# A change to a kernel

A Trainium2 kernel in Tile. Each change is traced through the code before it is run; then its result is given, and at the end why.

## The inputs

From the reference program:

~~~python
kernel_name = 'mk_gnn_ffn_d4_gnn_r8_af9ec4'
~~~

The reference program's inputs, by name, type and shape:

~~~text
x: float32 [384, 512]
src: int32 [6144]
dst: int32 [6144]
L0_gnn_Wv: float32 [512, 512]
L0_gnn_bv: float32 [512]
L0_gnn_Ww: float32 [1024, 1024]
L0_gnn_bw: float32 [1024]
L0_gnn_Wa: float32 [128, 1]
L0_gnn_ba: float32 [1]
L0_gnn_gamma: float32 [512]
L0_gnn_beta: float32 [512]
L1_gnn_W0: float32 [512, 512]
L1_gnn_b0: float32 [512]
L1_gnn_W1: float32 [512, 512]
L1_gnn_b1: float32 [512]
L1_gnn_W2: float32 [512, 512]
L1_gnn_b2: float32 [512]
L1_gnn_gn_weight: float32 [512]
L1_gnn_gn_bias: float32 [512]
L1_gnn_gn_mean_scale: float32 [512]
L1_ffn_w_up: float32 [256, 512]
L1_ffn_w_down: float32 [512, 256]
L2_gnn_W: float32 [512, 512]
L2_gnn_b: float32 [512]
L2_ffn_w_gating: float32 [512, 6]
L2_ffn_gamma: float32 [512]
L2_ffn_w1: float32 [6, 512, 256]
L2_ffn_w2: float32 [6, 256, 512]
L3_gnn_W_self: float32 [512, 512]
L3_gnn_W_neigh: float32 [512, 512]
L3_gnn_bias: float32 [512]
L3_gnn_gamma: float32 [512]
L3_gnn_beta: float32 [512]
L3_ffn_gate_w: float32 [64, 512]
L3_ffn_gate_b: float32 [64]
L3_ffn_w1: float32 [64, 512, 256]
L3_ffn_w3: float32 [64, 512, 256]
L3_ffn_w2: float32 [64, 256, 512]
~~~

## The kernel

This version passes the check below. Parts that the changes do not touch are left out, as marked.

~~~python
from contextlib import ExitStack
import concourse.bass as bass
import concourse.tile as tile
from concourse import mybir
from concourse._compat import with_exitstack
F32 = mybir.dt.float32
BF16 = mybir.dt.bfloat16
I32 = mybir.dt.int32
AF = mybir.ActivationFunctionType
OP = mybir.AluOpType
AX = mybir.AxisListType
P = 128
N = 384
NT = N // P
D = 512
KC = D // P
E = 6144
EC = E // P
H0 = 8
HD0 = D // H0
EW = 2 * D
LN_EPS = 1e-5
# ... lines 23 to 28 stand in the diff
        self.tiles, self.taken = [], 0
    def take(self, n=1):
        first, self.taken = self.taken, self.taken + n
        while len(self.tiles) < min(len(self.loads), first + self.slots):
            self.tiles.append(self.loads[len(self.tiles)]())
        got = self.tiles[first:first + n]
        return got if n > 1 else got[0]
@with_exitstack
def gnn_ffn_kernel(ctx: ExitStack, tc: tile.TileContext, a, out: bass.AP):
    nc = tc.nc
    V, S, G, T = nc.vector, nc.scalar, nc.gpsimd, nc.tensor
    const = ctx.enter_context(tc.tile_pool(name="const", bufs=1))
    wpool = ctx.enter_context(tc.tile_pool(name="weights", bufs=W_BUFS))
    act = ctx.enter_context(tc.tile_pool(name="act", bufs=2))
    rows = ctx.enter_context(tc.tile_pool(name="rows", bufs=3))
    sm = ctx.enter_context(tc.tile_pool(name="small", bufs=3))
    dram = ctx.enter_context(tc.tile_pool(name="dram", bufs=1, space=bass.MemoryType.DRAM))
    ps = ctx.enter_context(tc.tile_pool(name="ps", bufs=3, space=bass.MemoryType.PSUM))
    pt = ctx.enter_context(tc.tile_pool(name="pt", bufs=2, space=bass.MemoryType.PSUM))
    flip = [0]
    def evacuate(dst, src):
        flip[0] ^= 1
        if flip[0]:
            V.tensor_copy(dst, src)
        else:
            S.copy(dst, src)
    x = const.tile([P, NT, D], F32, name="x")
    nc.sync.dma_start(x, a["x"].rearrange("(t p) d -> p t d", p=P))
    srci = const.tile([P, EC], I32, name="srci")
    dsti = const.tile([P, EC], I32, name="dsti")
    nc.scalar.dma_start(srci, a["src"].rearrange("(p c) -> p c", c=EC))
    nc.scalar.dma_start(dsti, a["dst"].rearrange("(p c) -> p c", c=EC))
    def load_kn(src, k, n):
        def load():
            w = wpool.tile([P, 4 * D], F32, name="w8")
            v = w.rearrange("p (k n) -> p k n", k=k)
            nc.sync.dma_start(v, src.rearrange("(k p) n -> p k n", p=P))
            return v
        return load
    def load_pair(src1, src2):
        def load():
            w = wpool.tile([P, 4 * D], F32, name="w8")
            for i, s in enumerate((src1, src2)):
                k = s.shape[0] // P
                nc.sync.dma_start(w[:, i * 2 * D:(i + 1) * 2 * D].rearrange("p (k n) -> p k n", k=k),
# ... lines 74 to 79 stand in the diff
        [load_kn(a["L0_gnn_Wv"], KC, D)]
        + [load_kn(a["L0_gnn_Ww"][i * 2 * P:(i + 1) * 2 * P, :], 2, EW) for i in range(4)]
        + [load_kn(a[f"L1_gnn_W{i}"], KC, D) for i in range(3)]
        + [load_pair(a["L1_ffn_w_upT"], a["L1_ffn_w_downT"])]
# ... lines 84 to 90 stand in the diff
        r = (pool or rows).tile([P, n], F32, name="row" if pool is None else "row_" + name)
        nc.scalar.dma_start(r, bass.AP(tensor=v.tensor, offset=v.offset, ap=[[0, P], [1, n]]))
        return r
    jp = const.tile([P, P], I32, name="jp")
    G.iota(jp, pattern=[[1, P]], base=0, channel_multiplier=-1)
    ident = const.tile([P, P], F32, name="ident")
    V.tensor_scalar(ident, jp, 0.0, None, op0=OP.is_equal)
    identb = const.tile([P, P], BF16, name="identb")
    V.tensor_scalar(identb, jp, 0.0, None, op0=OP.is_equal)
    before = const.tile([P, P], F32, name="before")
    V.tensor_scalar(before, jp, 0.0, None, op0=OP.is_lt)
    nodes = const.tile([P, N], F32, name="nodes")
    G.iota(nodes, pattern=[[1, N]], base=0, channel_multiplier=0, allow_small_or_imprecise_dtypes=True)
    spare = const.tile([P, 1], F32, name="spare")
    G.iota(spare, pattern=[[0, 1]], base=N * N, channel_multiplier=1, allow_small_or_imprecise_dtypes=True)
    down16 = const.tile([P, 16], F32, name="down16")
    G.iota(down16, pattern=[[-1, 16]], base=16, channel_multiplier=0, allow_small_or_imprecise_dtypes=True)
    up16 = const.tile([P, 16], F32, name="up16")
    G.iota(up16, pattern=[[1, 16]], base=0, channel_multiplier=0, allow_small_or_imprecise_dtypes=True)
# ... lines 110 to 119 stand in the diff
        S.activation(dst, src, AF.Sqrt, bias=bias, scale=scale)
        V.reciprocal(dst, dst)
    def layernorm(src, dst=None):
        if dst is None:
            dst = act.tile([P, NT, D], F32, name="xn")
        st = sm.tile([P, NT, 6], F32, name="st")
        mv = sm.tile([P, NT, 2], F32, name="mv")
        for t in range(NT):
            V.bn_stats(st[:, t, :], src[:, t, :])
            V.bn_aggr(mv[:, t, :], st[:, t, :])
        rs = sm.tile([P, NT], F32, name="rs")
        rsqrt(rs, mv[:, :, 1], bias=eps)
        for t in range(NT):
            V.tensor_scalar(dst[:, t, :], src[:, t, :], mv[:, t, 0:1], rs[:, t:t + 1],
                            op0=OP.subtract, op1=OP.mult)
        return dst
    def transposed(src, kc=KC, dt=F32, pool=act):
        xT = pool.tile([P, kc, N], dt, name="xT")
        for k in range(kc):
            p = pt.tile([P, N], dt, name="tp")
            for t in range(NT):
                T.transpose(p[:, t * P:(t + 1) * P], src[:, t, k * P:(k + 1) * P],
                            ident if dt == F32 else identb)
            evacuate(xT[:, k, :], p)
        return xT
    def project(p, xT, t, w, kc=KC, start=True, stop=True):
        for k in range(kc):
            T.matmul(p, lhsT=xT[:, k, t * P:(t + 1) * P], rhs=w(k), start=start and k == 0,
                     stop=stop and k == kc - 1)
    def bc(v, shape, axis):
        return v.unsqueeze(axis).to_broadcast(shape)
    xn = layernorm(x)
    xT = transposed(xn)
    res = xn
    graph = ctx.enter_context(tc.tile_pool(name="graph", bufs=1))
# ... lines 155 to 159 left out
    qd = dram.tile([N, EW], F32, name="qd")
    mat = dram.tile([N * N + P, H0], F32, name="mat")
    attention = ExitStack()
    att = attention.enter_context(tc.tile_pool(name="att", bufs=1))
    vals = att.tile([P, NT, D], F32, name="vals")
    with ExitStack() as s1:
        ep = s1.enter_context(tc.tile_pool(name="edge", bufs=3))
        one = s1.enter_context(tc.tile_pool(name="one", bufs=1))
        fill = one.tile([P, 1152], F32, name="fill")
        G.memset(fill, NEG)
        reps = N * N * H0 // (P * 1152)
        nc.scalar.dma_start(
            mat[:N * N, :].rearrange("(p r f) h -> p r (f h)", p=P, r=reps),
            bc(fill, [P, reps, 1152], 1))
        srcf = one.tile([P, EC], F32, name="srcf")
        dstf = one.tile([P, EC], F32, name="dstf")
        V.tensor_copy(srcf, srci)
        V.tensor_copy(dstf, dsti)
        V.scalar_tensor_tensor(key, srcf, float(N), dstf, op0=OP.mult, op1=OP.add)
        wv, *ww = stream.take(5)
        bw = row("L0_gnn_bw", EW, one)
        for part, dst in ((0, pd), (1, qd)):
            for t in range(NT):
                sb = ep.tile([P, EW], F32, name="gp")
                for h in range(2):
                    p = ps.tile([P, D], F32, name="mm")
                    project(p, xT, t, lambda k: ww[2 * part + k // 2][:, k % 2, h * D:(h + 1) * D])
                    if part == 0:
                        evacuate(sb[:, h * D:(h + 1) * D], p)
                    else:
                        V.tensor_add(sb[:, h * D:(h + 1) * D], p, bw[:, h * D:(h + 1) * D])
                nc.scalar.dma_start(dst[t * P:(t + 1) * P, :], sb)
        dup = one.tile([P, EC], F32, name="dup")
        for c in range(0, EC, 4):
            p = pt.tile([P, 4, P], F32, name="tp")
# ... lines 195 to 201 stand in the diff
        V.tensor_scalar(dup, dup, 1.0, None, op0=OP.min)
        away = one.tile([P, EC], F32, name="away")
        V.tensor_scalar(away, key, -1.0, spare, op0=OP.mult, op1=OP.add)
        V.tensor_mul(away, away, dup)
        V.tensor_add(kidx, key, away)
        wa = row("L0_gnn_Wa", 2 * HD0, one)
        ba = row("L0_gnn_ba", 1, one)
        bv = row("L0_gnn_bv")
        for t in range(NT):
            p = ps.tile([P, D], F32, name="mm")
            project(p, xT, t, lambda k: wv[:, k, :])
            V.tensor_add(vals[:, t, :], p, bv)
        with tc.tile_pool(name="pa", bufs=1, space=bass.MemoryType.PSUM) as pa:
            pc = [pa.tile([P, N], F32, name=f"pc{t}") for t in range(NT)]
            pdeg = ps.tile([P, N], F32, name="mm")
            for c in range(EC):
                gp = ep.tile([P, EW], F32, name="gp")
                gq = ep.tile([P, EW], F32, name="gq")
                G.indirect_dma_start(out=gp, out_offset=None, in_=pd,
                                     in_offset=bass.IndirectOffsetOnAxis(ap=srci[:, c:c + 1], axis=0))
                G.indirect_dma_start(out=gq, out_offset=None, in_=qd,
                                     in_offset=bass.IndirectOffsetOnAxis(ap=dsti[:, c:c + 1], axis=0))
                os_ = ep.tile([P, N], BF16, name="os")
                od = ep.tile([P, N], BF16, name="od")
                V.tensor_scalar(os_, nodes, srcf[:, c:c + 1], None, op0=OP.is_equal)
                V.tensor_scalar(od, nodes, dstf[:, c:c + 1], None, op0=OP.is_equal)
                for t in range(NT):
                    T.matmul(pc[t], lhsT=os_[:, t * P:(t + 1) * P], rhs=od, start=c == 0, stop=c == EC - 1)
                T.matmul(pdeg, lhsT=onesb, rhs=od, start=c == 0, stop=c == EC - 1)
                V.tensor_add(gp, gp, gq)
                V.scalar_tensor_tensor(gp, gp, 0.01, gp, op0=OP.mult, op1=OP.max)
                g3 = gp.rearrange("p (h k) -> p h k", h=H0)
                V.tensor_mul(g3, g3, bc(wa, [P, H0, 2 * HD0], 1))
                w8 = ep.tile([P, H0], F32, name="w8")
                V.tensor_reduce(w8, g3, AX.X, OP.add)
# ... lines 237 to 242 left out
    ps2 = ctx.enter_context(tc.tile_pool(name="ps2", bufs=3, space=bass.MemoryType.PSUM))
    with ExitStack() as s2:
        mp = s2.enter_context(tc.tile_pool(name="mp", bufs=2))
        y = act.tile([P, NT, D], F32, name="y", bufs=1)
        for t in range(NT):
            m = mp.tile([P, N, H0], F32, name="m")
            nc.scalar.dma_start(m, mat[t * P * N:(t + 1) * P * N, :].rearrange("(p j) h -> p j h", j=N))
            mx = sm.tile([P, H0], F32, name="mx")
            V.tensor_reduce(mx, m.rearrange("p j h -> p h j"), AX.X, OP.max)
            V.tensor_scalar(mx, mx, NEG / 10, -1.0, op0=OP.max, op1=OP.mult)
            ex = mp.tile([P, H0, N], F32, name="ex")
            den = sm.tile([P, H0], F32, name="den")
            for h in range(H0):
                S.activation(ex[:, h, :], m[:, :, h], AF.Exp, bias=mx[:, h:h + 1], accum_out=den[:, h:h + 1])
            V.tensor_scalar(den, den, 1e-30, None, op0=OP.max)
            V.reciprocal(den, den)
            py = ps2.tile([P, D], F32, name="acc")
            for h in range(H0):
                p = pt.tile([P, NT, P], F32, name="tp")
                for j in range(NT):
                    T.transpose(p[:, j, :], ex[:, h, j * P:(j + 1) * P], ident)
                et = mp.tile([P, NT, P], F32, name="et", bufs=3)
                evacuate(et, p)
                for j in range(NT):
                    T.matmul(py[:, h * HD0:(h + 1) * HD0], lhsT=et[:, j, :],
                             rhs=vals[:, j, h * HD0:(h + 1) * HD0], start=j == 0, stop=j == NT - 1)
            V.tensor_mul(y[:, t, :].rearrange("p (h d) -> p h d", h=H0),
                         py.rearrange("p (h d) -> p h d", h=H0), bc(den, [P, H0, HD0], 2))
        lo = att.tile([P, NT, D], F32, name="lo")
        V.tensor_scalar(lo, y, 0.0, None, op0=OP.min)
        S.activation(lo, lo, AF.Exp)
        V.scalar_tensor_tensor(y, y, 0.0, res, op0=OP.max, op1=OP.add)
        V.scalar_tensor_tensor(y, lo, -1.0, y, op0=OP.add, op1=OP.add)
        layernorm(y, lo)
        gamma, beta = row("L0_gnn_gamma"), row("L0_gnn_beta")
        V.tensor_mul(lo, lo, bc(gamma, [P, NT, D], 1))
# ... lines 279 to 284 stand in the diff
    for t in range(NT):
        V.tensor_mul(hot[:, t], hot[:, t], bc(down16, [P, 3, 16], 1))
    top = sm.tile([P, NT, 3], F32, name="top")
    V.tensor_reduce(top, hot, AX.X, OP.max)
    some = sm.tile([P, NT, 3], F32, name="some")
    V.tensor_scalar(some, top, 0.5, None, op0=OP.is_gt)
    V.tensor_scalar(top, top, -1.0, 16.0, op0=OP.mult, op1=OP.add)
    V.tensor_mul(top, top, some)
    ival = sm.tile([P, NT], I32, name="ival")
    V.scalar_tensor_tensor(ival, top[:, :, 1], 16.0, top[:, :, 0], op0=OP.mult, op1=OP.add)
    isa = sm.tile([P, NT], I32, name="isa")
    V.tensor_copy(isa, top[:, :, 2])
    sh = sm.tile([P, NT, 2], I32, name="sh")
    V.tensor_tensor(sh[:, :, 0], ival, isa, op=OP.logical_shift_left)
    V.tensor_scalar(sh[:, :, 0], sh[:, :, 0], 255, None, op0=OP.bitwise_and)
    V.tensor_tensor(sh[:, :, 1], ival, isa, op=OP.logical_shift_right)
    ops = sm.tile([P, NT, 2], F32, name="ops")
    V.tensor_scalar(ops, xn[:, :, 39:41], 0.5, None, op0=OP.is_gt)
    left = sm.tile([P, NT], F32, name="left")
    V.tensor_mul(left, ops[:, :, 0], ops[:, :, 1])
    V.tensor_sub(ops[:, :, 1], ops[:, :, 1], left)
    V.tensor_scalar(left, xn[:, :, 0], 0.5, None, op0=OP.is_gt)
    V.tensor_mul(ops, ops, bc(left, [P, NT, 2], 2))
    shf = sm.tile([P, NT, 2], F32, name="shf")
    V.tensor_copy(shf, sh)
    V.tensor_mul(shf, shf, ops)
    ires = sm.tile([P, NT], I32, name="ires")
    V.tensor_add(ires, shf[:, :, 0], shf[:, :, 1])
    inib = sm.tile([P, NT, 2], I32, name="inib")
    V.tensor_scalar(inib[:, :, 0], ires, 15, None, op0=OP.bitwise_and)
    V.tensor_scalar(inib[:, :, 1], ires, 4, None, op0=OP.logical_shift_right)
    nib = sm.tile([P, NT, 2], F32, name="nib")
    V.tensor_copy(nib, inib)
    V.tensor_add(left, ops[:, :, 0], ops[:, :, 1])
    V.tensor_scalar(left, left, 2.0, None, op0=OP.mult)
# ... lines 320 to 327 left out
    V.tensor_scalar(dinv, din, 1.0, None, op0=OP.add)
    rsqrt(dinv, dinv)
    dcol = graph.tile([P, NT], F32, name="dcol")
    for t in range(NT):
        p = pt.tile([P, P], F32, name="tp")
        T.transpose(p, dinv[:, t * P:(t + 1) * P], ident)
        V.tensor_copy(dcol[:, t:t + 1], p[:, 0:1])
    A1 = graph.tile([P, NT, N], F32, name="A1")
    SN = graph.tile([P, NT, N], F32, name="SN")
    for t in range(NT):
        V.tensor_copy(A1[:, t, :], AT[:, t, :])
        V.tensor_add(A1[:, t, t * P:(t + 1) * P], A1[:, t, t * P:(t + 1) * P], ident)
        V.scalar_tensor_tensor(SN[:, t, :], A1[:, t, :], dcol[:, t:t + 1], dinv, op0=OP.mult, op1=OP.mult)
    dis = graph.tile([P, NT], F32, name="dis")
    V.tensor_reduce(dis, A1, AX.X, OP.add)
    rsqrt(dis, dis)
    rdeg = graph.tile([P, N], F32, name="rdeg")
    V.tensor_scalar(rdeg, din, 1.0, None, op0=OP.max)
# ... lines 346 to 348 left out
    xn = layernorm(x)
    hT = transposed(xn)
    cols = const.tile([P, 6, KC], F32, name="cols")
    nc.scalar.dma_start(cols, a["L1_gnn_cols"])
    for i in range(3):
        w = stream.take()
        xw = act.tile([P, NT, D], F32, name="y", bufs=1)
        for t in range(NT):
            p = ps.tile([P, D], F32, name="mm")
            project(p, hT, t, lambda k: w[:, k, :])
            evacuate(xw[:, t, :], p)
        hT = act.tile([P, KC, N], F32, name="xT")
        mean = sm.tile([P, KC], F32, name="mean")
        var = sm.tile([P, KC], F32, name="var")
        for f in range(KC):
            p = ps2.tile([P, N], F32, name="acc")
            for s in range(NT):
                T.matmul(p, lhsT=xw[:, s, f * P:(f + 1) * P], rhs=SN[:, s, :], start=s == 0, stop=s == NT - 1)
            S.activation(hT[:, f, :], p, AF.Relu, bias=cols[:, i, f:f + 1], accum_out=mean[:, f:f + 1])
# ... lines 368 to 374 stand in the diff
        for f in range(KC):
            V.tensor_scalar(hT[:, f, :], hT[:, f, :], var[:, f:f + 1], cols[:, 4, f:f + 1],
                            op0=OP.mult, op1=OP.add)
    for t in range(NT):
        p = pt.tile([P, D], F32, name="tp")
        for f in range(KC):
            T.transpose(p[:, f * P:(f + 1) * P], hT[:, f, t * P:(t + 1) * P], ident)
        V.tensor_add(x[:, t, :], x[:, t, :], p)
    quant = ExitStack()
    qp = quant.enter_context(tc.tile_pool(name="quant", bufs=1))
    def round_(dst, src, scale, low, high):
        r = qp.tile(list(src.shape), F32, name="rnd")
        V.tensor_scalar(r, src, scale, high, op0=OP.mult, op1=OP.min)
        V.tensor_scalar(r, r, low, MAGIC, op0=OP.max, op1=OP.add)
        V.tensor_scalar(dst, r, MAGIC, None, op0=OP.subtract)
    w = stream.take()
    wscale = sm.tile([P, 2], F32, name="wscale")
    for i in range(2):
        V.tensor_reduce(wscale[:, i:i + 1], w[:, i * 2 * D:(i + 1) * 2 * D], AX.X, OP.add,
                        apply_absolute_value=True)
    p = ps.tile([P, 2], F32, name="mm")
    T.matmul(p, lhsT=ones, rhs=wscale, start=True, stop=True)
    V.tensor_scalar(wscale, p, 1.0 / (2 * D * P), 1e-5, op0=OP.mult, op1=OP.max)
    winv = sm.tile([P, 2], F32, name="winv")
# ... lines 399 to 402 left out
    upq = wq[:, :2 * D].rearrange("p (k n) -> p k n", k=KC)
    downq = wq[:, 2 * D:].rearrange("p (k n) -> p k n", k=2)
    F1 = 2 * P
    def quantized(src, n, i):
        big = sm.tile([P, NT], F32, name="big")
        V.tensor_reduce(big, src, AX.X, OP.max, apply_absolute_value=True)
        V.tensor_scalar(big, big, 1e-5, None, op0=OP.max)
        scale = sm.tile([P, NT], F32, name="scale")
        V.reciprocal(scale, big)
        V.tensor_scalar(scale, scale, 127.0, None, op0=OP.mult)
        q = qp.tile([P, NT, n], BF16, name="q")
        for t in range(NT):
            round_(q[:, t, :], src[:, t, :], scale[:, t:t + 1], -128.0, 127.0)
        V.tensor_scalar(big, big, wscale[:, i:i + 1], 1.0 / 127.0, op0=OP.mult, op1=OP.mult)
        return q, big
    xn = layernorm(x)
    q, scale = quantized(xn, D, 0)
    qT = transposed(q, KC, BF16, qp)
    h1 = qp.tile([P, NT, F1], F32, name="h1")
    for t in range(NT):
        p = ps.tile([P, F1], F32, name="mm")
        project(p, qT, t, lambda k: upq[:, k, :])
        V.tensor_scalar(h1[:, t, :], p, scale[:, t:t + 1], 0.0, op0=OP.mult, op1=OP.max)
# ... lines 426 to 428 left out
    for t in range(NT):
        p = ps.tile([P, D], F32, name="mm")
        project(p, qT, t, lambda k: downq[:, k, :], kc=2)
        V.scalar_tensor_tensor(x[:, t, :], p, scale[:, t:t + 1], x[:, t, :], op0=OP.mult, op1=OP.add)
    quant.close()
    xn = layernorm(x)
    xT = transposed(xn)
    w = stream.take()
    b = row("L2_gnn_b")
    g = act.tile([P, NT, D], F32, name="y", bufs=1)
    for t in range(NT):
        p = ps.tile([P, D], F32, name="mm")
        project(p, xT, t, lambda k: w[:, k, :])
        V.tensor_add(g[:, t, :], p, b)
        V.tensor_scalar(g[:, t, :], g[:, t, :], dis[:, t:t + 1], None, op0=OP.mult)
    for t in range(NT):
# ... lines 445 to 458 stand in the diff
                for k in range(KC):
                    T.matmul(p, lhsT=gate[:, k, c], rhs=xT[:, k, :], start=k == 0, stop=k == KC - 1)
                S.activation(hid[:, m, :], p, func)
                if value is not None:
                    p = ps.tile([P, N], F32, name="mm")
                    for k in range(KC):
                        T.matmul(p, lhsT=value[:, k, c], rhs=xT[:, k, :], start=k == 0, stop=k == KC - 1)
                    V.tensor_mul(hid[:, m, :], hid[:, m, :], p)
            return hid, w2
        def output(e, hid, w2):
            for t in range(NT):
                p = ps2.tile([P, D], F32, name="acc")
# ... lines 471 to 483 stand in the diff
    nc.scalar.dma_start(wg, a["L2_ffn_w_gating"].rearrange("(k p) e -> p k e", p=P))
    pr = sm.tile([P, NT, E2], F32, name="pr")
    for t in range(NT):
        p = ps.tile([P, E2], F32, name="mm")
        project(p, xT, t, lambda k: wg[:, k, :])
        V.tensor_copy(pr[:, t, :], p)
    g1 = sm.tile([P, NT], F32, name="g1")
    g2 = sm.tile([P, NT], F32, name="g2")
    sh6 = [P, NT, E2]
    V.tensor_reduce(g1, pr, AX.X, OP.max)
    V.tensor_sub(pr, pr, bc(g1, sh6, 2))
    S.activation(pr, pr, AF.Exp)
    V.tensor_reduce(g1, pr, AX.X, OP.add)
    V.reciprocal(g1, g1)
    V.tensor_mul(pr, pr, bc(g1, sh6, 2))
    V.tensor_reduce(g1, pr, AX.X, OP.max)
    comb = const.tile(sh6, F32, name="comb")
    V.tensor_tensor(comb, pr, bc(g1, sh6, 2), op=OP.is_equal)
    V.tensor_mul(comb, comb, bc(down16[:, :E2], sh6, 1))
    V.tensor_reduce(g2, comb, AX.X, OP.max)
    V.tensor_tensor(comb, comb, bc(g2, sh6, 2), op=OP.is_equal)
    rest = sm.tile(sh6, F32, name="rest")
    V.tensor_mul(rest, pr, comb)
    V.tensor_sub(rest, pr, rest)
    V.tensor_reduce(g2, rest, AX.X, OP.max)
    V.scalar_tensor_tensor(g2, g1, 1e-9, g2, op0=OP.add, op1=OP.add)
    V.reciprocal(g2, g2)
    V.tensor_mul(g1, g1, g2)
    V.tensor_mul(comb, comb, bc(g1, sh6, 2))
    xn = layernorm(xn)
    gamma = row("L2_ffn_gamma")
    V.tensor_mul(xn, xn, bc(gamma, [P, NT, D], 1))
    xT = transposed(xn)
    def load_l2():
        w = stream.take()
        return (w[:, :2 * D].rearrange("p (k n) -> p k n", k=KC), None,
                w[:, 2 * D:].rearrange("p (k n) -> p k n", k=2))
    experts(xT, load_l2, E2, AF.Gelu, lambda t, e: comb[:, t, e:e + 1])
    xn = layernorm(x)
    xT = transposed(xn)
    ws, wn = stream.take(2)
    hn = act.tile([P, NT, D], F32, name="y", bufs=1)
    for t in range(NT):
# ... lines 527 to 533 stand in the diff
        project(p, xT, t, lambda k: ws[:, k, :], stop=False)
        for s in range(NT):
            T.matmul(p, lhsT=AT[:, s, t * P:(t + 1) * P], rhs=hn[:, s, :], start=False, stop=s == NT - 1)
        V.tensor_add(h[:, t, :], p, b)
    layernorm(h, hn)
    gamma, beta = row("L3_gnn_gamma"), row("L3_gnn_beta")
    V.tensor_mul(hn, hn, bc(gamma, [P, NT, D], 1))
    V.tensor_add(hn, hn, bc(beta, [P, NT, D], 1))
# ... lines 542 to 547 stand in the diff
    NG = 8
    GE = E3 // NG
    score = moe.tile([P, NT, E3], F32, name="score", bufs=1)
    pick = moe.tile([P, NT, E3], F32, name="pick", bufs=1)
    for t in range(NT):
        p = ps.tile([P, E3], F32, name="mm")
        project(p, xT, t, lambda k: gw[:, k, :])
        S.activation(score[:, t, :], p, AF.Sigmoid)
        V.tensor_add(pick[:, t, :], score[:, t, :], gb)
    best = sm.tile([P, NT, NG, 8], F32, name="best", bufs=1)
    for t in range(NT):
        for g in range(NG):
            V.max(best[:, t, g, :], pick[:, t, g * GE:(g + 1) * GE])
    gs = sm.tile([P, NT, NG], F32, name="gs")
    V.tensor_add(gs, best[:, :, :, 0], best[:, :, :, 1])
    for t in range(NT):
        sh8 = [P, NG, NG]
        gt = sm.tile(sh8, F32, name="gt")
        eq = sm.tile(sh8, F32, name="eq")
        V.tensor_tensor(gt, bc(gs[:, t, :], sh8, 1), bc(gs[:, t, :], sh8, 2), op=OP.is_gt)
        V.tensor_tensor(eq, bc(gs[:, t, :], sh8, 1), bc(gs[:, t, :], sh8, 2), op=OP.is_equal)
        V.tensor_mul(eq, eq, first8)
        V.tensor_add(gt, gt, eq)
        rank = sm.tile([P, NG], F32, name="rank")
        V.tensor_reduce(rank, gt, AX.X, OP.add)
        V.tensor_scalar(rank, rank, 3.5, None, op0=OP.is_lt)
        pk = pick[:, t, :].rearrange("p (g e) -> p g e", g=NG)
        V.tensor_mul(pk, pk, bc(rank, [P, NG, GE], 2))
        V.tensor_scalar(rank, rank, 1.0, -NEG, op0=OP.subtract, op1=OP.mult)
        V.tensor_add(pk, pk, bc(rank, [P, NG, GE], 2))
        v8 = sm.tile([P, 8], F32, name="v8")
        V.max(v8, pick[:, t, :])
# ... lines 580 to 604 stand in the diff
    d = {k: np.asarray(v) for k, v in inputs.items()}
    for name in ("L1_ffn_w_up", "L1_ffn_w_down", "L2_gnn_W", "L3_gnn_W_self", "L3_gnn_W_neigh", "L3_ffn_gate_w"):
        d[name + "T"] = d.pop(name).T
    d["L0_gnn_Wa"] = d["L0_gnn_Wa"].reshape(-1)
    cols = [d.pop("L1_gnn_" + n) for n in ("b0", "b1", "b2", "gn_weight", "gn_bias", "gn_mean_scale")]
    d["L1_gnn_cols"] = np.stack([c.reshape(KC, P).T for c in cols], axis=1)
    return {k: np.ascontiguousarray(v) for k, v in d.items()}
def kernel(**inputs):
    import concourse.bacc as _bacc
    from concourse.bass_utils import run_bass_kernel_spmd as _run
    nc = _bacc.Bacc("TRN2", target_bir_lowering=False, num_devices=1)
    arrays, args = {}, {}
    for name, v in _laid_out(inputs).items():
        arrays[f"in_{name}_dram"] = v
# ... lines 619 to 624 left out
~~~

## The check

Each version is built for the chip and then run in the instruction-level simulator with its race detector on. The run must end, and the outputs must be finite and agree with the reference within bounds. A version can fail by a data race, a semaphore race, a deadlock, NaN or inf, wrong values, a read of memory that it has not written, or a refusal by the build. The simulator fills memory that was never written with NaN and refuses most reads of bytes that still belong to an earlier tile. Tile gives a tile its slot at its first write; tiles of one tag take their slots in the order in which the code first writes them, while other ready work may be reordered; a deadlock over slots is found when the kernel is built. The race detector takes semaphore waits and drains, with what follows from them, as order. Queue order serves between TensorE's matmuls and transposes, except in the row-tile case below; on another engine it does not order a compute instruction's write after an earlier compute instruction's read, whatever the distance. It also counts as data races, when nothing orders them, two engines on one PSUM bank and 32-partition quadrant, reads included; two matmuls from different row tiles of one tiling mode into one bank and quadrant; and two Pool instructions in which different Q7 cores both read or both write the same 16 partitions, the cores being counted from each operand's start partition. A wait on an engine's compute instruction covers its earlier compute instructions. Most reads of SBUF or PSUM bytes last written under another tensor's name are refused, padding included.

## Change 1, to the kernel above

~~~diff
--- before.py
+++ after.py
@@ -23,6 +23,20 @@
 MAGIC = 12582912.0
 NEG = -1.0e30
 W_BUFS = 7
+STATIC = 7
+SINGLES = 14
+HALF = P // 2
+FAR = 1.0e6
+AHEAD = 4
+BLOCKS = [(r,) for r in range(STATIC)]
+_twos = [(r, r + 1) for r in range(SINGLES, 64, 2)]
+for _r in range(STATIC, SINGLES):
+    BLOCKS += _twos[:3] + [(_r,)]
+    _twos = _twos[3:]
+BLOCKS += _twos
+GROUPS = [[(r,) for r in range(STATIC)], [(r,) for r in range(STATIC, SINGLES)]]
+_twos = [(r, r + 1) for r in range(SINGLES, 64, 2)]
+GROUPS += [_twos[i:i + 5] for i in range(0, len(_twos), 5)]
 class WeightStream:
     def __init__(self, loads, slots):
         self.loads, self.slots = loads, slots
@@ -74,6 +88,18 @@
                                   s.rearrange("(k p) n -> p k n", p=P))
             return w
         return load
+    late, order = [], []
+    def load_expert(r):
+        def load():
+            e = r if r < STATIC else nc.values_load(order[0][0:1, r:r + 1], engines=[mybir.EngineType.SP],
+                                                    min_val=0, max_val=E3 - 1)
+            w = wpool.tile([P, 2, KC, 2 * P], F32, name="w8")
+            for i, n in enumerate(("L3_ffn_w1", "L3_ffn_w3")):
+                nc.sync.dma_start(w[:, i], a[n][bass.ds(e, 1)].rearrange("o (p k) n -> p (o k) n", p=P))
+            w2 = late[0].tile([P, 2, D], F32, name="w4")
+            nc.sync.dma_start(w2, a["L3_ffn_w2"][bass.ds(e, 1)].rearrange("o (p k) n -> p (o k) n", p=P))
+            return w, w2
+        return load
     E2 = a["L2_ffn_w1"].shape[0]
     E3 = a["L3_ffn_w1"].shape[0]
     stream = WeightStream(
@@ -84,7 +110,7 @@
         + [load_kn(a["L2_gnn_WT"], KC, D)]
         + [load_pair(a["L2_ffn_w1"][e], a["L2_ffn_w2"][e]) for e in range(E2)]
         + [load_kn(a["L3_gnn_W_selfT"], KC, D), load_kn(a["L3_gnn_W_neighT"], KC, D)]
-        + [load_pair(a["L3_ffn_w1"][e], a["L3_ffn_w3"][e]) for e in range(E3)],
+        + [load_expert(r) for b in BLOCKS for r in b],
         W_BUFS)
     def row(name, n=D, pool=None):
         v = a[name]
@@ -110,10 +136,24 @@
     first8 = const.tile([P, 8, 8], F32, name="first8")
     G.iota(first8, pattern=[[-1, 8], [1, 8]], base=0, channel_multiplier=0, allow_small_or_imprecise_dtypes=True)
     V.tensor_scalar(first8, first8, 0.0, None, op0=OP.is_lt)
+    trib = const.tile([P, P], BF16, name="trib")
+    V.tensor_scalar(trib, jp, 0.0, None, op0=OP.is_gt)
+    slots = const.tile([P, P], F32, name="slots")
+    G.iota(slots, pattern=[[1, P]], base=1, channel_multiplier=0, allow_small_or_imprecise_dtypes=True)
+    lane = const.tile([P, 1], F32, name="lane")
+    G.iota(lane, pattern=[[0, 1]], base=1, channel_multiplier=1, allow_small_or_imprecise_dtypes=True)
     onesb = const.tile([P, P], BF16, name="onesb")
     V.memset(onesb, 1.0)
     ones = const.tile([P, P], F32, name="ones")
     V.memset(ones, 1.0)
+    first_row = const.tile([64, 64], F32, name="first_row")
+    V.tensor_scalar(first_row, nodes[:64, :64], -1.0, float(STATIC), op0=OP.mult, op1=OP.add)
+    V.tensor_scalar(first_row, first_row, 0.0, 1000.0, op0=OP.max, op1=OP.mult)
+    first_col = const.tile([64, 1], F32, name="first_col")
+    V.tensor_scalar(first_col, lane[:64, :], -1.0, float(STATIC + 1), op0=OP.mult, op1=OP.add)
+    V.tensor_scalar(first_col, first_col, 0.0, 1000.0, op0=OP.max, op1=OP.mult)
+    eid = const.tile([64, 1], F32, name="eid")
+    V.tensor_scalar(eid, lane[:64, :], -1.0, None, op0=OP.add)
     eps = const.tile([P, 1], F32, name="eps")
     V.memset(eps, LN_EPS)
     def rsqrt(dst, src, bias=0.0, scale=1.0):
@@ -195,7 +235,7 @@
             for i in range(4):
                 T.transpose(p[:, i, :], key[:, c + i:c + i + 1].to_broadcast([P, P]), ident)
             for i in range(4):
-                j = sm.tile([P, P], F32, name="junk")
+                j = sm.tile([P, P], F32, name="junk", bufs=2)
                 V.scalar_tensor_tensor(j, p[:, i, :], key[:, c + i:c + i + 1], before,
                                        op0=OP.is_equal, op1=OP.mult,
                                        accum_out=dup[:, c + i:c + i + 1])
@@ -279,6 +319,7 @@
         V.tensor_add(lo, lo, bc(beta, [P, NT, D], 1))
         V.tensor_add(x, x, lo)
     attention.close()
+    late.append(ctx.enter_context(tc.tile_pool(name="late", bufs=7)))
     xn = layernorm(x)
     hot = sm.tile([P, NT, 3, 16], F32, name="hot")
     V.tensor_scalar(hot, xn[:, :, 64:112].rearrange("p t (f k) -> p t f k", f=3), 0.5, None, op0=OP.is_gt)
@@ -368,7 +409,7 @@
         V.scalar_tensor_tensor(mean, mean, 1.0 / N, cols[:, 5, :], op0=OP.mult, op1=OP.mult)
         for f in range(KC):
             V.tensor_scalar(hT[:, f, :], hT[:, f, :], mean[:, f:f + 1], None, op0=OP.subtract)
-            j = sm.tile([P, N], F32, name="sq")
+            j = sm.tile([P, N], F32, name="sq", bufs=2)
             S.activation(j, hT[:, f, :], AF.Square, accum_out=var[:, f:f + 1])
         rsqrt(var, var, bias=eps, scale=1.0 / N)
         V.tensor_mul(var, var, cols[:, 3, :])
@@ -445,14 +486,14 @@
         p = ps2.tile([P, D], F32, name="acc")
         for s in range(NT):
             T.matmul(p, lhsT=A1[:, s, t * P:(t + 1) * P], rhs=g[:, s, :], start=s == 0, stop=s == NT - 1)
-        r = sm.tile([P, D], F32, name="r512")
+        r = sm.tile([P, D], F32, name="r512", bufs=2)
         S.activation(r, p, AF.Relu, scale=dis[:, t:t + 1])
         V.tensor_add(x[:, t, :], x[:, t, :], r)
     moe = ctx.enter_context(tc.tile_pool(name="moe", bufs=2))
     def experts(xT, load, count, func, weight):
         def hidden(e):
             gate, value, w2 = load()
-            hid = moe.tile([P, 2, N], F32, name="hid")
+            hid = hp.tile([P, 2, N], F32, name="hid")
             for m in range(2):
                 c = slice(m * P, (m + 1) * P)
                 p = ps.tile([P, N], F32, name="mm")
@@ -471,13 +512,19 @@
                 for m in range(2):
                     T.matmul(p, lhsT=hid[:, m, t * P:(t + 1) * P], rhs=w2[:, m, :], start=m == 0, stop=m == 1)
                 V.scalar_tensor_tensor(x[:, t, :], p, weight(t, e), x[:, t, :], op0=OP.mult, op1=OP.add)
-        waiting = None
-        for e in range(count):
-            h = hidden(e)
-            if waiting is not None:
-                output(e - 1, *waiting)
-            waiting = h
-        output(count - 1, *waiting)
+        with tc.tile_pool(name="hidden", bufs=2) as hp:
+            waiting = None
+            for e in range(count):
+                h = hidden(e)
+                if waiting is not None:
+                    output(e - 1, *waiting)
+                waiting = h
+            output(count - 1, *waiting)
+    rows_of = [moe.tile([P, D], F32, name=f"xg{i}", bufs=1) for i in range(AHEAD)]
+    for r in rows_of:
+        G.memset(r, 0.0)
+    parts = dram.tile([8 * N, D], F32, name="parts")
+    nc.gpsimd.dma_start(parts.rearrange("(p r) d -> p r d", p=P), bc(rows_of[0], [P, 8 * N // P, D], 1))
     xn = layernorm(x)
     xT = transposed(xn)
     wg = const.tile([P, KC, E2], F32, name="wg")
@@ -527,7 +574,7 @@
         p = ps.tile([P, D], F32, name="mm")
         project(p, xT, t, lambda k: wn[:, k, :])
         evacuate(hn[:, t, :], p)
-    h = moe.tile([P, NT, D], F32, name="h", bufs=1)
+    h = act.tile([P, NT, D], F32, name="xn")
     b = row("L3_gnn_bias")
     for t in range(NT):
         p = ps2.tile([P, D], F32, name="acc")
@@ -542,6 +589,8 @@
     V.tensor_add(x, x, hn)
     xn = layernorm(x)
     xT = transposed(xn)
+    xnd = dram.tile([N, D], F32, name="xnd")
+    nc.scalar.dma_start(xnd.rearrange("(t p) d -> p t d", p=P), xn)
     gw = moe.tile([P, KC, E3], F32, name="gw", bufs=1)
     nc.scalar.dma_start(gw, a["L3_ffn_gate_wT"].rearrange("(k p) e -> p k e", p=P))
     gb = row("L3_ffn_gate_b", E3, const)
@@ -580,25 +629,230 @@
         left8 = sm.tile([P, E3], F32, name="left8")
         V.match_replace(left8, v8, pick[:, t, :], 2 * NEG)
         V.tensor_tensor(pick[:, t, :], pick[:, t, :], left8, op=OP.not_equal)
+    pickb = moe.tile([P, NT, E3], BF16, name="pickb", bufs=1)
+    V.tensor_copy(pickb, pick)
+    p = ps.tile([P, NT, E3], F32, name="mm")
+    T.matmul(p, lhsT=trib, rhs=pickb, start=True, stop=False)
+    T.matmul(p[:, 1, :], lhsT=onesb, rhs=pickb[:, 0, :], start=False, stop=False)
+    for s in range(2):
+        T.matmul(p[:, 2, :], lhsT=onesb, rhs=pickb[:, s, :], start=False, stop=s == 1)
+    place0 = moe.tile([P, NT, E3], F32, name="place0", bufs=1)
+    V.scalar_tensor_tensor(place0, p, 1.0, pick, op0=OP.add, op1=OP.mult)
+    prow = ps2.tile([E3, E3], F32, name="acc")
+    for t in range(NT):
+        T.matmul(prow, lhsT=onesb[:, :E3], rhs=pickb[:, t, :], start=t == 0, stop=t == NT - 1)
+    crow = moe.tile([E3, E3], F32, name="crow", bufs=1)
+    V.tensor_add(crow, prow, first_row)
+    pcol = ps2.tile([E3, 1], F32, name="acc")
+    for t in range(NT):
+        T.matmul(pcol, lhsT=pickb[:, t, :], rhs=onesb[:, 0:1], start=t == 0, stop=t == NT - 1)
+    ccol = moe.tile([E3, 1], F32, name="ccol", bufs=1)
+    V.tensor_add(ccol, pcol, first_col)
+    ahead = moe.tile([E3, E3], F32, name="ahead", bufs=1)
+    V.scalar_tensor_tensor(ahead, crow, ccol, before[:E3, :E3], op0=OP.is_equal, op1=OP.mult)
+    rankcol = moe.tile([E3, 1], F32, name="rankcol", bufs=1)
+    V.scalar_tensor_tensor(ahead, crow, ccol, ahead, op0=OP.is_gt, op1=OP.add, accum_out=rankcol)
+    perm = moe.tile([E3, E3], F32, name="perm", bufs=1)
+    V.tensor_scalar(perm, nodes[:E3, :E3], rankcol, None, op0=OP.is_equal)
     V.tensor_mul(pick, pick, score)
     tot = sm.tile([P, NT], F32, name="tot")
     V.tensor_reduce(tot, pick, AX.X, OP.add)
     V.reciprocal(tot, tot)
     for t in range(NT):
         V.tensor_scalar(pick[:, t, :], pick[:, t, :], tot[:, t:t + 1], 2.5, op0=OP.mult, op1=OP.mult)
-    def load_w2(e):
-        def load():
-            w = moe.tile([P, 2, D], F32, name="w4", bufs=3)
-            nc.sync.dma_start(w, a["L3_ffn_w2"][e].rearrange("(k p) n -> p k n", p=P))
-            return w
-        return load
-    stream2 = WeightStream([load_w2(e) for e in range(E3)], 3)
-    def load_l3():
-        w = stream.take()
-        return (w[:, :2 * D].rearrange("p (k n) -> p k n", k=KC),
-                w[:, 2 * D:].rearrange("p (k n) -> p k n", k=KC), stream2.take())
-    experts(xT, load_l3, E3, AF.Silu, lambda t, e: pick[:, t, e:e + 1])
-    nc.sync.dma_start(out.rearrange("(t p) d -> p t d", p=P), x)
+    told = moe.tile([P, NT, E3, 6], BF16, name="told", bufs=1)
+    left = moe.tile([P, NT, E3], F32, name="left", bufs=1)
+    nth = moe.tile([P, NT, E3], F32, name="nth", bufs=1)
+    has = moe.tile([P, NT, E3], F32, name="has", bufs=1)
+    for t in range(NT):
+        V.tensor_copy(told[:, t, :, 0], lane.to_broadcast([P, E3]))
+        V.memset(told[:, t, :, 1], float(t * P))
+    def tell(place, wt, c):
+        V.tensor_scalar(has[:, :, c], place[:, :, c], 0.5, None, op0=OP.is_gt)
+        for t in range(NT):
+            V.tensor_tensor_scan(nth[:, t, c], ones[:, :c.stop - c.start], has[:, t, c],
+                                 nth[:, t, c.start - 1:c.start] if c.start else 0.0, op0=OP.mult, op1=OP.add)
+        V.tensor_copy(told[:, :, c, 2], wt[:, :, c])
+        V.tensor_sub(left[:, :, c], wt[:, :, c], told[:, :, c, 2])
+        V.tensor_copy(told[:, :, c, 3], left[:, :, c])
+        V.tensor_sub(left[:, :, c], left[:, :, c], told[:, :, c, 3])
+        V.tensor_copy(told[:, :, c, 4], left[:, :, c])
+        V.tensor_copy(told[:, :, c, 5], nth[:, :, c])
+    tell(place0, pick, slice(0, STATIC))
+    place = moe.tile([P, NT, E3], F32, name="place", bufs=1)
+    weight = moe.tile([P, NT, E3], F32, name="weight", bufs=1)
+    ordi = moe.tile([1, E3], I32, name="ordi", bufs=1)
+    p = ps2.tile([1, E3], F32, name="acc")
+    T.matmul(p, lhsT=eid, rhs=perm, start=True, stop=True)
+    V.tensor_copy(ordi, p)
+    order.append(ordi)
+    for src, dst in ((place0, place), (pick, weight)):
+        p = pt.tile([E3, N], F32, name="tp")
+        for t in range(NT):
+            T.transpose(p[:, t * P:(t + 1) * P], src[:, t, :], ident)
+        turn = moe.tile([E3, N], F32, name="turn", bufs=2)
+        evacuate(turn, p)
+        p = ps.tile([P, NT, E3], F32, name="mm")
+        for t in range(NT):
+            T.matmul(p[:, t, :], lhsT=turn[:, t * P:(t + 1) * P], rhs=perm, start=True, stop=True)
+        evacuate(dst, p)
+    tell(place, weight, slice(STATIC, E3))
+    limit = moe.tile([P, E3], F32, name="limit", bufs=1)
+    V.memset(limit[:, :SINGLES], float(P))
+    V.memset(limit[:, SINGLES:], float(HALF))
+    hasb = moe.tile([P, NT, E3], BF16, name="pickb", bufs=1)
+    V.tensor_scalar(hasb, place, 0.5, None, op0=OP.is_gt)
+    p = ps2.tile([P, E3], F32, name="acc")
+    for t in range(NT):
+        T.matmul(p, lhsT=onesb, rhs=hasb[:, t, :], start=t == 0, stop=t == NT - 1)
+    most = moe.tile([P, E3], F32, name="most", bufs=1)
+    V.scalar_tensor_tensor(most, p, float(N), limit, op0=OP.add, op1=OP.subtract)
+    many = moe.tile([P, 1], I32, name="many", bufs=1)
+    V.tensor_reduce(many, most, AX.X, OP.max)
+    with ExitStack() as s3:
+        ex = s3.enter_context(tc.tile_pool(name="experts", bufs=2))
+        tables = {}
+        def table(g):
+            blocks = GROUPS[g]
+            n = len(blocks)
+            two = len(blocks[0]) == 2
+            p = ps.tile([P, n, 2, 6], F32, name="mm")
+            for i, b in enumerate(blocks):
+                sel = ex.tile([P, NT, P], BF16, name="sel")
+                if two:
+                    V.tensor_tensor(sel.rearrange("p t (h c) -> p t h c", h=2),
+                                    slots[:, :HALF].unsqueeze(1).unsqueeze(1).to_broadcast([P, NT, 2, HALF]),
+                                    bc(place[:, :, b[0]:b[0] + 2], [P, NT, 2, HALF], 3), op=OP.is_equal)
+                else:
+                    src = place0 if b[0] < STATIC else place
+                    V.tensor_tensor(sel, bc(slots, [P, NT, P], 1), bc(src[:, :, b[0]], [P, NT, P], 2),
+                                    op=OP.is_equal)
+                for t in range(NT):
+                    T.matmul(p[:, i, :len(b), :], lhsT=sel[:, t, :], rhs=told[:, t, b[0]:b[0] + len(b), :],
+                             start=t == 0, stop=t == NT - 1)
+            num = ex.tile([P, n], F32, name="num")
+            wts = ex.tile([P, n], F32, name="wts")
+            nthc = ex.tile([P, n], F32, name="nthc")
+            none = ex.tile([P, n], F32, name="none")
+            src = ex.tile([P, n], I32, name="src")
+            dst = ex.tile([P, n], I32, name="dst")
+            for h in range(2 if two else 1):
+                c = slice(h * HALF, (h + 1) * HALF) if two else slice(0, P)
+                V.tensor_reduce(num[c], p[c, :, h, 0:2], AX.X, OP.add)
+                V.tensor_reduce(wts[c], p[c, :, h, 2:5], AX.X, OP.add)
+                V.tensor_copy(nthc[c], p[c, :, h, 5])
+            V.tensor_scalar(none, num, 0.0, FAR, op0=OP.is_equal, op1=OP.mult)
+            V.scalar_tensor_tensor(src, num, -1.0, none, op0=OP.add, op1=OP.add)
+            V.scalar_tensor_tensor(none, num, 8.0, none, op0=OP.mult, op1=OP.add)
+            V.scalar_tensor_tensor(dst, nthc, -9.0, none, op0=OP.add, op1=OP.add)
+            for i, b in enumerate(blocks):
+                tables[b] = src[:, i:i + 1], dst[:, i:i + 1], wts[:, i:i + 1]
+        def gather(i):
+            b = BLOCKS[i]
+            if b not in tables:
+                table(next(g for g, bs in enumerate(GROUPS) if b in bs))
+            r = rows_of[i % AHEAD]
+            G.indirect_dma_start(out=r, out_offset=None, in_=xnd,
+                                 in_offset=bass.IndirectOffsetOnAxis(ap=tables[b][0], axis=0),
+                                 bounds_check=N - 1, oob_is_err=False)
+        def turned(i):
+            p = pt.tile([P, KC, P], F32, name="tp")
+            r = rows_of[i % AHEAD].rearrange("c (p k) -> c k p", k=KC)
+            for k in range(KC):
+                T.transpose(p[:, k, :], r[:, k, :], ident)
+            xe = ex.tile([P, KC, P], F32, name="xe")
+            evacuate(xe, p)
+            return xe
+        def halves(b):
+            return [slice(0, P)] if len(b) == 1 else [slice(0, HALF), slice(HALF, P)]
+        def hidden(b, xe, ws):
+            p = ps.tile([P, 2, 2 * P], F32, name="mm")
+            for k in range(KC):
+                for c, (w, _) in zip(halves(b), ws):
+                    T.matmul(p[c], lhsT=xe[:, k, c], rhs=w[:, :, k, :], start=k == 0, stop=k == KC - 1)
+            hid = ex.tile([P, 2 * P], F32, name="hide")
+            S.activation(hid, p[:, 0, :], AF.Silu)
+            V.tensor_mul(hid, hid, p[:, 1, :])
+            return hid
+        def turned_hidden(hid):
+            p = pt.tile([P, 2, P], F32, name="tp")
+            v = hid.rearrange("c (p m) -> c m p", m=2)
+            for m in range(2):
+                T.transpose(p[:, m, :], v[:, m, :], ident)
+            hT = ex.tile([P, 2, P], F32, name="hT")
+            evacuate(hT, p)
+            return hT
+        def output(b, hT, ws):
+            _, dst, wts = tables[b]
+            p = ps2.tile([P, D], F32, name="acc")
+            for m in range(2):
+                for c, (_, w2) in zip(halves(b), ws):
+                    T.matmul(p[c], lhsT=hT[:, m, c], rhs=w2[:, m, :], start=m == 0, stop=m == 1)
+            ye = ex.tile([P, D], F32, name="ye", bufs=3)
+            V.tensor_scalar(ye, p, wts, None, op0=OP.mult)
+            G.indirect_dma_start(out=parts, out_offset=bass.IndirectOffsetOnAxis(ap=dst, axis=0),
+                                 in_=ye, in_offset=None, bounds_check=8 * N - 1, oob_is_err=False)
+        for i in range(AHEAD - 1):
+            gather(i)
+        xe = turned(0)
+        waiting = None
+        for i, b in enumerate(BLOCKS):
+            ws = stream.take(len(b))
+            ws = ws if len(b) == 2 else [ws]
+            hid = hidden(b, xe, ws)
+            if i + AHEAD - 1 < len(BLOCKS):
+                gather(i + AHEAD - 1)
+            if i + 1 < len(BLOCKS):
+                xe = turned(i + 1)
+            if waiting is not None:
+                output(*waiting)
+            waiting = b, turned_hidden(hid), ws
+        output(*waiting)
+    count = nc.values_load(many[0:1, 0:1], min_val=0, max_val=2 * N)
+    with tc.If(count > N), ExitStack() as s4:
+        op_ = s4.enter_context(tc.tile_pool(name="overflow", bufs=2))
+        far = op_.tile([P, NT, E3], F32, name="far", bufs=1)
+        V.tensor_tensor(far, place, bc(limit, [P, NT, E3], 1), op=OP.is_gt)
+        V.tensor_mul(far, far, weight)
+        for r in range(E3):
+            w = wpool.tile([P, 4 * D], F32, name="w8")
+            e = nc.values_load(ordi[0:1, r:r + 1], engines=[mybir.EngineType.SP], min_val=0, max_val=E3 - 1)
+            for i, n in enumerate(("L3_ffn_w1", "L3_ffn_w3")):
+                nc.sync.dma_start(w[:, i * 2 * D:(i + 1) * 2 * D].rearrange("p (k n) -> p k n", k=KC),
+                                  a[n][bass.ds(e, 1)].rearrange("o (k p) n -> p (o k) n", p=P))
+            w2 = late[0].tile([P, 2, D], F32, name="w4")
+            nc.sync.dma_start(w2, a["L3_ffn_w2"][bass.ds(e, 1)].rearrange("o (k p) n -> p (o k) n", p=P))
+            gate = w[:, :2 * D].rearrange("p (k n) -> p k n", k=KC)
+            value = w[:, 2 * D:].rearrange("p (k n) -> p k n", k=KC)
+            hid = op_.tile([P, 2, N], F32, name="ohid")
+            for m in range(2):
+                c = slice(m * P, (m + 1) * P)
+                p = ps.tile([P, N], F32, name="mm")
+                for k in range(KC):
+                    T.matmul(p, lhsT=gate[:, k, c], rhs=xT[:, k, :], start=k == 0, stop=k == KC - 1)
+                S.activation(hid[:, m, :], p, AF.Silu)
+                p = ps.tile([P, N], F32, name="mm")
+                for k in range(KC):
+                    T.matmul(p, lhsT=value[:, k, c], rhs=xT[:, k, :], start=k == 0, stop=k == KC - 1)
+                V.tensor_mul(hid[:, m, :], hid[:, m, :], p)
+            for t in range(NT):
+                p = ps2.tile([P, D], F32, name="acc")
+                for m in range(2):
+                    T.matmul(p, lhsT=hid[:, m, t * P:(t + 1) * P], rhs=w2[:, m, :], start=m == 0, stop=m == 1)
+                V.scalar_tensor_tensor(x[:, t, :], p, far[:, t, r:r + 1], x[:, t, :], op0=OP.mult, op1=OP.add)
+    view = parts.rearrange("(t p j) d -> t p j d", t=NT, p=P)
+    for t in range(NT):
+        lo, hi = (wpool.tile([P, 4, D], F32, name="w8") for _ in range(2))
+        nc.sync.dma_start(lo, view[t, :, 0:4, :])
+        nc.sync.dma_start(hi, view[t, :, 4:8, :])
+        p = ps.tile([P, D], F32, name="mm")
+        for j in range(4):
+            T.matmul(p, lhsT=ident, rhs=hi[:, j, :], start=j == 0, stop=j == 3)
+        V.tensor_add(lo[:, 0:2, :], lo[:, 0:2, :], lo[:, 2:4, :])
+        V.tensor_add(lo[:, 0, :], lo[:, 0, :], lo[:, 1, :])
+        V.tensor_add(x[:, t, :], x[:, t, :], lo[:, 0, :])
+        V.tensor_add(x[:, t, :], x[:, t, :], p)
+        nc.scalar.dma_start(out[t * P:(t + 1) * P, :], x[:, t, :])
 _OUT = (N, D)
 def _laid_out(inputs):
     import numpy as np
~~~

### Trace

1. The hunks, in order:
   - Constants: `BLOCKS`, `GROUPS`, `HALF`, `FAR`, `AHEAD`.
   - `load_expert`: tags `w8` (7 slots) and `w4` (pool `late`, 7 slots), with a register index `e` for r ≥ 7. The stream's expert loads are replaced.
   - Constants `trib`, `slots`, `lane`, `first_row`, `first_col`, `eid`.
   - `junk`, `sq` and `r512` drop to 2 buffers. `late` opens after `attention.close()`.
   - `hid` moves to pool `hidden`. `xg0..3` and DRAM `parts` are added. `h` takes tag `xn`. DRAM `xnd` is added.
   - Ranking: `place0`, `crow`, `ccol`, `perm`, `ordi`, `told`, `place`, `weight`, `many`.
   - Block loop: tables, gather, transpose, matmuls, scatter. Then the overflow `If` and the final sum.

2. Stream timing. Is `late[0]` or `order[0]` used before it exists? Before the experts stand 5+3+1+1+E2+2 = 12+E2 loads. The first `take(5)` builds loads 0..6, none of them an expert. The first expert take has first = 12+E2 and builds through 18+E2, which is r = 0..6, all static. r ≥ 7 is built only at the second expert take. `order.append(ordi)` stands before the loop, and `late` is appended before any take that reaches an expert. Both exist in time.

3. Block lists. Seven statics come first. Then (14,15),(16,17),(18,19),(7), three more pairs, (8), and so on; 21 pairs are used, and four remain after 13. That gives 25 pairs and 14 singles, 64 experts. The pairs form five groups of five.

4. Rank. `first_row[j]` = max(7-j,0)·1000 and `first_col[p]` = max(8-(p+1),0)·1000, which is the same function. Counts are at most 384, so experts 0..6 take ranks 0..6. `before` holds j<p and breaks ties, so `rankcol` is a permutation. `perm[e,r]` is one-hot, and `eid`ᵀ·`perm` gives the expert at rank r. The values are small integers, exact in fp32.

5. Prefix. `trib[p,j]` is 1 for j>p, so output row j counts the earlier picks. Tile 1 adds tile 0, and tile 2 adds tiles 0 and 1. One `start=True` covers the [P,3,64] region, and the later matmuls find its bits set and add. Region 1 has no `stop`; the Trainium skill's PSUM page says that `last_mm` has no observable effect. Place is thus 1-based, and 0 where not picked.

6. Who writes `told`? Columns 0 and 1 are written for all experts, and columns 2..5 by `tell` on 0..6 and then 7..63. `nth[:, t, 6:7]` seeds the second scan and was written by the first. Lane ≤128, t·128 and nth ≤8 are exact in BF16; the weight is split in three BF16 parts. All bytes are written before the tables that need them.

7. Table, pair (14,15). `sel` columns 0..63 match place of 14 and columns 64..127 match place of 15. `p[c,:,h]` picks the matching column at partitions 0 or 64. Each entry's `start` clears bits, not data, and earlier entries are already finished. num = token+1, src = token, dst = 8(token+1)+nth-9 = 8·token+nth-1, range 0..3071. An empty slot has src 999999 and dst 999991, both refused by the bounds check and skipped.

8. Table slots: `src`, `dst` and `wts` have two buffers, while group 1 (singles 7..13) lives almost to the end. Does group 3 deadlock? The order of groups is 0, 2, 1, 3. Group 3 is made by `gather(13)` at i=10; group 1 holds one slot and group 2 the other. Group 2's `wts` and `dst` are last read by output of block 12, emitted at i=13. That output needs `turned_hidden(12)`, whose `tp` tile follows the `tp` tile of `turned(13)`, which needs `gather(13)`.

9. Does `gather(13)` need the blocked tiles? It reads only `src`. Group 2's `src` is last read by `gather(12)`, so its slot frees. `num`, `none` and `src` of group 3 do not read `wts` or `dst`. The blocked `wts` reduce holds one `mm` bank of three; `hidden(11)` and `hidden(12)` run in the other two. Output 12 then frees `wts` and `dst`. The cycle is broken provided ready Vector work may pass the blocked reduce, which the stated scheduling permits. Groups 4 to 6 repeat this with group 1 still in one slot. Group 1 itself waits on output 6, whose `tp` tile precedes it.

10. Weights. At block i the load of tile first+6 needs the `w4` slot of first-1, read by output i-1, emitted later. Neither output i-1 nor `hidden(i)` needs that load. For a pair, the tiles needed are first and first+1, loaded long before. No cycle.

11. Rows. `gather(i+3)` writes `xg[(i+3)%4]`, last read by `turned(i-1)`, already emitted, so Tile's dependency orders it. Skipped rows keep old finite data or the memset zero. Their weight is 0 and their destination is skipped. No NaN enters.

12. Index layouts. `xe[p,k]` holds column p·4+k; w1/w3 rows are p·4+k. `hid` is split as p·2+m; w2 as p·2+k. Both agree. `hidden` writes [128,512] fp32, one 2 KiB bank. The halves go to partitions 0..63 and 64..127, so each `start` clears its own quadrants. K is 128 for both, so there are no distinct row tiles.

13. Overflow. `many` = max(count+384-limit) ≤ 704 < 768. Inside `If`, `far` keeps exactly the places above the limit. `xT` is still the L3 tile, as no later `xT` is made. Unscattered rows of `parts` stay zero from the Pool DMA. That fill's source `xg0` is memset first, and the later scatters depend on it through `parts`. w1 uses "(k p)" here, matching `xT`; w2 uses "(p k)" rows... against `hid[:, m]`, which comes from column slice m·P.

14. Step 13 is corrected on its last clause: the printed overflow w2 line reads `"o (k p) n -> p (o k) n"` for both weight kinds, agreeing with the slices.

15. Operands. Gathers and scatters are on Pool. Pool never touches PSUM. PSUM has 3+2+3 = 8 banks. VectorE ops take at most one PSUM tensor. `pickb` is reused after its matmul readers.

16. Space. In the expert phase: weights 57344, late 28672, act 30720, rows 6144, experts about 16000, moe about 22800, graph about 18500, const and small about 30100. That is near 210500 of about 212,800 bytes. The exact sum includes omitted lines, so it stays a residual risk.

17. Final sum. `view[t,p,j]` is row 8·token+j. Rows 0..3 are added on Vector and 4..7 by `ident` matmuls, each once.

18. No fault was followed to failure. The riskiest access is the table slot reuse of step 8, closed by `gather` reading only `tables[b][0]`. The forecast is a pass, with residual risk from space or slots at the build.

Verdict before the run: it passes the check (chance of passing: 73 in 100).

### Result

The version deadlocked.

~~~text
DeadlockException: Deadlock detected!
Tile wts_3981 (needed by I-3987, InstTensorReduce from kernel.py::742) is waiting for a slot of tag 'wts' (without tag= or offset=, a tile's tag is its name) of pool 'experts' (bufs=2); all of that tag's slots are held by wts_3553, wts_3747.
Tile sel_4438 (needed by I-4439, InstTensorTensor from kernel.py::723) is waiting for a slot of tag 'sel' (without tag= or offset=, a tile's tag is its name) of pool 'experts' (bufs=2); all of that tag's slots are held by sel_4428, sel_4433.
Tile w4_4151 (needed by I-4152, InstDMACopy from kernel.py::100) is waiting for a slot of tag 'w4' (without tag= or offset=, a tile's tag is its name) of pool 'late' (bufs=7); all of that tag's slots are held by w4_3862, w4_3877, w4_3929, w4_3944, w4_4034, w4_4084, w4_4099.
If the tiles on a line above must be live at the same time, raise bufs= for their tag or give some of them another tag.
  line 875, in kernel: with tile.TileContext(nc) as tc:
~~~

## Trying a fix

The first line names group 3's `wts_3981`, needed by I-3987. Both slots of `wts` belong to groups 2 and 1, `wts_3553` and `wts_3747`. Group 2's is last read by output 12, emitted at i=13; group 3 is written by `gather(13)` at i=10. Output 12 needs the `tp` tile after that of `turned(13)`, which needs `gather(13)`. Step 9 lets `src` pass the blocked reduce, but `num[c]` of h=1 stands after it and reads the same `p`; no waiting `src`, `dst` or `mm` is listed, so that read was likely held behind it. `sel_4438` and `w4_4151` are consequences. Groups 1, 2 and 3 are live together, so `wts` gets three slots, and `dst`, read by the same outputs, does too. `src` ends at the gathers, so two suffice.

~~~diff
--- before.py
+++ after.py
@@ -732,9 +732,9 @@
                              start=t == 0, stop=t == NT - 1)
             num = ex.tile([P, n], F32, name="num")
-            wts = ex.tile([P, n], F32, name="wts")
+            wts = ex.tile([P, n], F32, name="wts", bufs=3)
             nthc = ex.tile([P, n], F32, name="nthc")
             none = ex.tile([P, n], F32, name="none")
             src = ex.tile([P, n], I32, name="src")
-            dst = ex.tile([P, n], I32, name="dst")
+            dst = ex.tile([P, n], I32, name="dst", bufs=3)
             for h in range(2 if two else 1):
                 c = slice(h * HALF, (h + 1) * HALF) if two else slice(0, P)
~~~

Group 1 plus two neighbouring pair groups is the most that outputs keep live: group 2 ends at output 12, before group 4 at i=17, and the later groups repeat this. Three slots of `wts` and `dst` therefore let every table finish at once. The extra space is at most 64 bytes per partition. The remaining risk is a fault that the deadlock hid: the total of SBUF, a race, or the overflow branch, none of which has yet been run. Chance of passing: 77 in 100.

The patched version was refused by the build.

~~~text
NotImplementedError: out of registers and spilling not implemented
Failure during register allocation:
No available registers for SP_tmp_5586
Allocatable registers: 54
  Neighbor SP_tmp_5584 is using register Some(10)
  Neighbor SP_bcreg0_lo is using register Some(8)
  Neighbor SP_tmp_load_ordi_3215_5158 is using register Some(54)
  Neighbor SP_tmp_load_ordi_3215_3849 is using register Some(19)
  Neighbor SP_tmp_load_ordi_3215_4318 is using register Some(31)
  Neighbor SP_tmp_load_ordi_3215_4689 is using register Some(41)
  Neighbor SP_tmp_load_ordi_3215_5447 is using register Some(12)
  Neighbor SP_tmp_load_ordi_3215_3931 is using register Some(22)
  Neighbor SP_tmp_load_ordi_3215_4205 is using register Some(28)
  Neighbor SP_tmp_load_ordi_3215_4607 is using register Some(38)
  ... and 44 more neighbors
Computing register values again before their reads did not free enough registers.
[cut]
~~~

### A second try, on top of the first

The table deadlock is gone; the build reaches register allocation, where a fault it hid shows. SP has 54 allocatable registers. The stream makes 57 `values_load` calls, r=7..63, and the overflow loop 64. Each reads only `ordi`, written once, so all are ready together, while the DMAs that use each `e` wait for `w8` and `w4` slots. The neighbours, `SP_tmp_load_ordi_3215_3849` to `_5447`, suggest that loads were moved far ahead of their DMAs; the list is cut after ten. Calling them inside `load` does not order them. A repair can hold a later load until an earlier expert's DMA. Each index is therefore copied into a slot-limited tile `ix`, released only after a Vector copy that reads the landed `w2`. The overflow loop has the same slip.

~~~diff
--- before.py
+++ after.py
@@ -92,6 +92,10 @@
     def load_expert(r):
         def load():
-            e = r if r < STATIC else nc.values_load(order[0][0:1, r:r + 1], engines=[mybir.EngineType.SP],
-                                                    min_val=0, max_val=E3 - 1)
+            e = r
+            if r >= STATIC:
+                ix = late[0].tile([1, 2], I32, name="ix", bufs=4)
+                V.tensor_copy(ix[:, 0:1], order[0][0:1, r:r + 1])
+                e = nc.values_load(ix[0:1, 0:1], engines=[mybir.EngineType.SP],
+                                   min_val=0, max_val=E3 - 1)
             w = wpool.tile([P, 2, KC, 2 * P], F32, name="w8")
             for i, n in enumerate(("L3_ffn_w1", "L3_ffn_w3")):
@@ -99,4 +103,6 @@
             w2 = late[0].tile([P, 2, D], F32, name="w4")
             nc.sync.dma_start(w2, a["L3_ffn_w2"][bass.ds(e, 1)].rearrange("o (p k) n -> p (o k) n", p=P))
+            if r >= STATIC:
+                V.tensor_copy(ix[:, 1:2], w2[0:1, 0, 0:1])
             return w, w2
         return load
@@ -817,5 +823,7 @@
         for r in range(E3):
             w = wpool.tile([P, 4 * D], F32, name="w8")
-            e = nc.values_load(ordi[0:1, r:r + 1], engines=[mybir.EngineType.SP], min_val=0, max_val=E3 - 1)
+            ix = op_.tile([1, 2], I32, name="ix")
+            V.tensor_copy(ix[:, 0:1], ordi[0:1, r:r + 1])
+            e = nc.values_load(ix[0:1, 0:1], engines=[mybir.EngineType.SP], min_val=0, max_val=E3 - 1)
             for i, n in enumerate(("L3_ffn_w1", "L3_ffn_w3")):
                 nc.sync.dma_start(w[:, i * 2 * D:(i + 1) * 2 * D].rearrange("p (k n) -> p k n", k=KC),
@@ -823,4 +831,5 @@
             w2 = late[0].tile([P, 2, D], F32, name="w4")
             nc.sync.dma_start(w2, a["L3_ffn_w2"][bass.ds(e, 1)].rearrange("o (k p) n -> p (o k) n", p=P))
+            V.tensor_copy(ix[:, 1:2], w2[0:1, 0, 0:1])
             gate = w[:, :2 * D].rearrange("p (k n) -> p k n", k=KC)
             value = w[:, 2 * D:].rearrange("p (k n) -> p k n", k=KC)
~~~

With four `ix` slots, the index of a later expert can be loaded only after the `w2` DMA four experts before it, so about four indices and their address temporaries live at once, far below 54; the overflow loop keeps two. No cycle arises, as each `ix` waits only for an earlier DMA. The copies add small tiles, 128 bytes and 64 bytes at 32 each. Faults that the build has not reached, in races or values, remain the main risk. Chance of passing: 66 in 100.

The patched version passed the check.

The run confirms that the patches together build and pass in the simulator; the patched version was not run on a chip. They cure both faults. Given up is some overlap: an indexed expert now waits for the `w2` DMA four experts earlier. The overflow copies were not tested alone, and nothing printed shows whether the check's inputs take the overflow branch.

## Why change 1 failed

The deciding rule is the slot rule: a tile takes its slot at its first write, and the slot comes free after the last use of the tile that held it. A slot whose holder is last read by an output that depends on the waiting table's own gather cannot come free while that gather is itself held behind the write that waits for the slot. Before the change no expert tables or gathers existed, so no such ring could form.

The second fault has its own rule, borne out by the allocator's message: a register stays occupied from its load to the last instruction that uses it, and SP has a fixed number to give. A load whose only input is ready early may be placed far ahead of its DMAs. No dependency here bounds how many are live. Before the change the expert loads used Python integers as indices, so they needed no `values_load`.

On a chip. The build stops while the instructions are being ordered, so no program exists and nothing reaches a chip.

The trace in hindsight. Step 8 found the right wait and the right `tp` order. Step 9 then let it go: "The cycle is broken provided ready Vector work may pass the blocked reduce". That other ready work may be reordered is permission, not a promise that the later reads of `p` pass a reduce waiting for a slot. The forecast leaned on it, and step 18 repeated it as "closed by `gather` reading only `tables[b][0]`". Some later Vector work did pass: the slots held by `sel_4428` and `sel_4433`, numbered well after `wts_3981`, were taken at a first write by Vector. That the second half's reads of `p` did not pass is inferred from the deadlock and from the missing `dst` line in the message.

The printed code shows the hazard without running: `V.tensor_reduce(wts[c], ...)` of the first half stands before the second half's `num[c]` reduce, which `src` needs. Three live groups against two slots could be counted from step 8.

Step 9's "Groups 4 to 6 repeat this" therefore repeats, for groups 4 and 6, the hazard, not its closure. Step 10's load arithmetic holds: `w4` is a victim of the missing output.

Step 1 noted a register index `e` for r ≥ 7, but no step counted the registers live at once. Step 18 left its residual risk at "space or slots". Step 16 formed only an approximate total of space; neither failure was about space, and the patched version builds.

The last clause of step 13 is false, and step 14 rightly corrects it; it caused neither failure. The printed overflow line for `L3_ffn_w2` reads `"o (k p) n -> p (o k) n"`, which matches `hid[:, m, :]`, taken there from the column slice at m·P.

To carry over. When tables are made ahead of use with rotating slots, count how many groups are live at once, and treat as a cycle any wait for a slot that only work depending on the waiting table's own results can free. Do not close it on the scheduler overtaking a blocked instruction. Count the registers of run-time indices in the same way, and bound them by a dependency.
